# A change to a kernel

A Trainium2 kernel in Tile for eight cores. Each change is traced through the code before it is run; then its result is given, and at the end why.

## The inputs

From the reference program:

~~~python
kernel_name = 'mk_audio_tower_d1_tok_audfeat2048_r4_b63ad5'
~~~

The reference program's inputs, by name, type and shape, before any split over the cores:

~~~text
x: bfloat16 [128, 375, 64]
L0_tok_W: bfloat16 [1024, 512]
L0_tok_b: bfloat16 [512]
L0_tok_g1: bfloat16 [1024]
L0_tok_b1: bfloat16 [1024]
L0_tok_g2: bfloat16 [512]
L0_tok_b2: bfloat16 [512]
L0_attn_Wq: bfloat16 [512, 16, 128]
L0_attn_Wk: bfloat16 [512, 4, 128]
L0_attn_Wv: bfloat16 [512, 4, 128]
L0_attn_Wo: bfloat16 [2048, 512]
L0_ffn_gate_w: bfloat16 [512, 8]
L0_ffn_w1: bfloat16 [8, 512, 448]
L0_ffn_w2: bfloat16 [8, 448, 512]
L0_ffn_w3: bfloat16 [8, 512, 448]
L0_ffn_sw1: bfloat16 [512, 448]
L0_ffn_sw2: bfloat16 [448, 512]
L0_ffn_sw3: bfloat16 [512, 448]
L0_ffn_expert_bias: bfloat16 [8]
~~~

## The kernel

This version passes the check below.

~~~python
from contextlib import ExitStack
from concourse import mybir
from concourse.dve_ops import TENSOR_MUL_SAT
import concourse.bass as bass
from concourse.masks import make_identity
from concourse.replica_groups import get_cc_xor_peer_info
F32 = mybir.dt.float32
F32R = mybir.dt.float32r
F16 = mybir.dt.float16
I32 = mybir.dt.int32
ET = mybir.EngineType
BF = mybir.dt.bfloat16
ACT = mybir.ActivationFunctionType
ALU = mybir.AluOpType
AX = mybir.AxisListType
NB = 16
NP = 23
NT = NB * NP
TS = [(0, 128), (128, 128), (256, 112)]
H, G, D = 16, 4, 128
E, HID = 8, 448
KB = 1024
EW = 3584 + 2048
def input_shard_spec():
    return {"x": (("core_a", "core_b", "hbm"), None, None)}
def kernel(tc, ins, outs):
    nc = tc.nc
    out = outs[0]
    x = ins["x"]
    with tc.sbuf_pool(name="wexp", bufs=1) as o1, tc.sbuf_pool(name="ovB", bufs=1) as ob, \
         tc.sbuf_pool(name="ovC", bufs=1) as oc, \
         tc.sbuf_pool(name="wts", bufs=1) as wp, tc.sbuf_pool(name="act", bufs=1) as ap, \
         tc.sbuf_pool(name="tmp", bufs=2) as tp, tc.psum_pool(name="ps", bufs=1) as pp:
        nc.scalar.preload_act_table_set("natural_log_exp_and_others")
        ident = wp.tile([128, 128], BF, name="ident")
        make_identity(nc, ident[:])
        xt = [o1.tile([128, 1024], BF, name=f"xt{i}", offset=2 * KB * i) for i in range(3)]
        wtok = o1.tile([128, 8, 512], BF, name="wtok", offset=6 * KB)
        wr = o1.tile([128, 8, 512], F32R, name="wr", offset=14 * KB)
        xT = o1.tile([128, 8, NT], F32R, name="xT", offset=30 * KB)
        def load_x(q, i, row, b0, nb, p0, np_):
            src = x[b0:b0 + nb, p0 * 16:(p0 + np_) * 16, :].rearrange("b (p i) f -> b p (i f)", i=16)
            dst = xt[i][row:row + nb * np_, :]
            if nb == 1:
                q.dma_start(out=dst, in_=src[0])
            else:
                q.dma_start(out=dst.rearrange("(b p) f -> b p f", p=np_), in_=src)
        vecs = wp.tile([16, 128], BF, name="vecs")
        brow = wp.tile([1, 512], BF, name="brow")
        pieces = []
        for b in range(NB):
            t0 = b * NP
            while t0 < (b + 1) * NP:
                i = t0 // 128
                t1 = min((b + 1) * NP, (i + 1) * 128)
                pieces.append((i, t0 - i * 128, b, 1, t0 - b * NP, t1 - t0))
                t0 = t1
        nc.sync.dma_start(out=vecs[0:8, :], in_=ins["L0_tok_g1"].rearrange("(k p) -> k p", p=128))
        nc.scalar.dma_start(out=vecs[8:16, :], in_=ins["L0_tok_b1"].rearrange("(k p) -> k p", p=128))
        wsrc = ins["L0_tok_W"].rearrange("(k p) h -> p k h", p=128)
        qs = [nc.sync, nc.scalar]
        for j in range(4):
            load_x(qs[j % 2], *pieces[j])
        for j in range(4, 12):
            load_x(nc.gpsimd, *pieces[j])
        for j in range(4):
            (nc.scalar if j == 1 else nc.sync).dma_start(out=wtok[:, 2 * j:2 * j + 2, :], in_=wsrc[:, 2 * j:2 * j + 2, :])
        for j in range(12, len(pieces)):
            load_x(nc.sync, *pieces[j])
        nc.gpsimd.dma_start(out=brow[:], in_=ins["L0_tok_b"].rearrange("(o h) -> o h", o=1))
        bc = o1.tile([128, 2, 512], BF, name="bc", offset=42 * KB)
        for j, nm in enumerate(["L0_tok_g2", "L0_tok_b2"]):
            nc.sync.dma_start(out=bc[:, j, :], in_=ins[nm][:].partition_broadcast(128))
        ebias = wp.tile([128, 8], BF, name="ebias")
        nc.gpsimd.dma_start(out=ebias[:], in_=ins["L0_ffn_expert_bias"][:].partition_broadcast(128))
        wg = wp.tile([128, 4, 8], BF, name="wg")
        nc.gpsimd.dma_start(out=wg[:], in_=ins["L0_ffn_gate_w"].rearrange("(k p) e -> p k e", p=128))
        wk = ob.tile([128, 4, 512], BF, name="wk", offset=0)
        nc.sync.dma_start(out=wk[:], in_=ins["L0_attn_Wk"].rearrange("(k p) h d -> p k (h d)", p=128))
        wv = ob.tile([128, 4, 512], BF, name="wv", offset=4 * KB)
        nc.sync.dma_start(out=wv[:], in_=ins["L0_attn_Wv"].rearrange("(k p) h d -> p k (h d)", p=128))
        wq = [oc.tile([128, 4, 512], BF, name=f"wq{g}", offset=4 * g * KB) for g in range(G)]
        qsrc = ins["L0_attn_Wq"].rearrange("(k p) h d -> p k (h d)", p=128)
        for g in range(G):
            nc.sync.dma_start(out=wq[g][:], in_=qsrc[:, :, g * 512:(g + 1) * 512])
        wo = [ob.tile([128, 4, 512], BF, name=f"wo{g}", offset=(8 + 4 * g) * KB) for g in range(G)]
        osrc = ins["L0_attn_Wo"].rearrange("(h p) c -> p h c", p=128)
        for g in range(G):
            nc.sync.dma_start(out=wo[g][:], in_=osrc[:, 4 * g:4 * g + 4, :])
        def load_ffn(t, s1, s3, s2):
            a = t[:, 0:3584].rearrange("p (k c) -> p k c", k=4)
            c = t[:, 3584:EW].rearrange("p (k c) -> p k c", k=4)
            s1 = s1.rearrange("(k p) h -> p k h", p=128)
            s3 = s3.rearrange("(k p) h -> p k h", p=128)
            nc.sync.dma_start(out=a[:, :, 0:384], in_=s1[:, :, 0:384])
            nc.sync.dma_start(out=a[:, :, 512:896], in_=s3[:, :, 0:384])
            nc.sync.dma_start(out=a[:, :, 384:448], in_=s3[:, :, 384:448])
            nc.sync.dma_start(out=a[:, :, 448:512], in_=s1[:, :, 384:448])
            nc.sync.dma_start(out=c[:, 0:3, :], in_=s2[0:384, :].rearrange("(k p) c -> p k c", p=128))
            nc.sync.dma_start(out=c[0:64, 3, :], in_=s2[384:448, :])
        wsh = wp.tile([128, EW], BF, name="wsh")
        load_ffn(wsh[:], ins["L0_ffn_sw1"], ins["L0_ffn_sw3"], ins["L0_ffn_sw2"])
        identF = wp.tile([128, 128], F32, name="identF")
        nc.vector.tensor_copy(identF[:], ident[:])
        ones = wp.tile([128, 128], BF, name="ones")
        nc.vector.memset(ones[:], 1.0)
        eps6 = wp.tile([128, 1], F32, name="eps6")
        nc.vector.memset(eps6[:], 1e-6)
        eps5 = wp.tile([128, 1], F32, name="eps5")
        nc.vector.memset(eps5[:], 1e-5)
        lnsc = wp.tile([128, 1], F32, name="lnsc")
        nc.vector.memset(lnsc[:], -0.5 * 4.852030263919617)
        iota8 = wp.tile([128, 3, 8], F32, name="iota8")
        nc.gpsimd.iota(iota8[:], pattern=[[0, 3], [1, 8]], base=0, channel_multiplier=0,
                       allow_small_or_imprecise_dtypes=True)
        wgr = wp.tile([128, 4, 8], F32R, name="wgr")
        tri = wp.tile([128, 128], BF, name="tri")
        nc.gpsimd.memset(tri[:], 1.0)
        nc.gpsimd.affine_select(tri[:], tri[:], pattern=[[1, 128]], compare_op=ALU.is_gt, fill=0.0, base=0,
                                channel_multiplier=-1)
        ones8 = wp.tile([128, 8], F32, name="ones8")
        nc.vector.memset(ones8[:], 1.0)
        slotid = wp.tile([128, 6], F32, name="slotid")
        nc.gpsimd.iota(slotid[:], pattern=[[128, 6]], base=0, channel_multiplier=1, allow_small_or_imprecise_dtypes=True)
        rsel = wp.tile([2, 2, 128], F32R, name="rsel")
        nc.gpsimd.tensor_copy(rsel[:], identF[0:2, 0:2].unsqueeze(2).to_broadcast([2, 2, 128]))
        def rstd_of(var, eps, P, nm):
            r = tp.tile([128, 1], F32, name="rs_" + nm, tag="rstd", bufs=6)
            nc.scalar.activation(r[:P], var, ACT.Ln, bias=eps[:P])
            nc.scalar.activation(r[:P], r[:P], ACT.Exp, scale=-0.5)
            return r
        def stats(src_chunks, P):
            nch = len(src_chunks)
            st = tp.tile([128, nch, 6], F32, name="st", tag=f"st{nch}", bufs=3)
            for j, s in enumerate(src_chunks):
                nc.vector.bn_stats(st[:P, j, :], s)
            mv = tp.tile([128, 2], F32, name="mv", tag="mv", bufs=6)
            nc.vector.bn_aggr(mv[:P], st[:P])
            return mv
        def neg_mean_rstd(mv, r, P):
            nb = tp.tile([128, 1], F32, name="nb", tag="nb", bufs=4)
            nc.vector.tensor_scalar(nb[:P], mv[:P, 0:1], r[:P], -1.0, ALU.mult, ALU.mult)
            return nb
        h1 = [ap.tile([128, 512], F32, name=f"h1_{i}") for i in range(3)]
        OC = 16 * KB
        xqT = oc.tile([128, 4, NT], BF, name="xqT", offset=OC)
        xqP = oc.tile([128, 4, NB, 32], BF, name="xqP", offset=OC + 3 * KB)
        kT = oc.tile([128, G, NT], BF, name="kT", offset=OC + 7 * KB)
        vt = oc.tile([128, 4, 512], BF, name="vt", offset=OC + 10 * KB)
        PB = 55 * KB
        oT = oc.tile([128, H, NT], BF, name="oT", offset=OC + 14 * KB)
        gb = wp.tile([128, 16], F32, name="gb")
        gbr = o1.tile([128, 8, 128], BF, name="gbr", offset=49 * KB)
        nc.vector.memset(gbr[:], 0.0)
        pick1 = wp.tile([1, 128], BF, name="pick1")
        nc.vector.memset(pick1[:], 0.0)
        nc.vector.memset(pick1[:, 1:2], 1.0)
        cs = o1.tile([2, 512], F32R, name="cs", offset=47 * KB)
        mstack = ExitStack()
        mstack.enter_context(tc.manual_schedule(engines={ET.PE, ET.DVE, ET.Activation}))
        warm = o1.tile([128, 512], BF, name="warm", offset=60 * KB)
        nc.vector.memset(warm[:], 0.0)
        pwm = pp.tile([128, 512], F32, name="pwm", tag="mm", bufs=4)
        for j in range(10):
            nc.tensor.matmul(pwm[:], warm[:, 0:128], warm[:], start=True, stop=True)
        pv_ = pp.tile([128, 16], BF, name="pvec", tag="mm", bufs=4)
        nc.tensor.transpose(pv_[:], vecs[:], ident[0:16, 0:16])
        nc.vector.tensor_copy(gb[:], pv_[:])
        nc.vector.tensor_copy(gbr[:, :, 0:2], pv_[:].rearrange("p (t k) -> p k t", t=2))
        mx_, ep_ = {}, {}
        ptrs = {}
        def xt_t(i, q):
            t0, P = TS[i]
            ptr = pp.tile([128, 4, 128], BF, name="ptr", tag="mm", bufs=4)
            for k in range(4):
                nc.tensor.transpose(ptr[:, k, :P], xt[i][:P, (4 * q + k) * 128:(4 * q + k + 1) * 128], ident[:P, :P])
            ptrs[i, q] = ptr
        def xt_e(i, q):
            t0, P = TS[i]
            fn = nc.vector.tensor_copy if (i, q) == (0, 0) else nc.scalar.copy
            fn(xT[:, 4 * q:4 * q + 4, t0:t0 + P], ptrs[i, q][:, :, :P])
        def emit_stats(i):
            t0, P = TS[i]
            mv = stats([xt[i][:P, 0:512], xt[i][:P, 512:1024]], P)
            ms = tp.tile([128, 2], F32, name="ms", tag="ms", bufs=3)
            nc.vector.tensor_scalar_mul(ms[:P, 0:1], mv[:P, 0:1], -1.0)
            epb = tp.tile([128, 1], F32, name="epb", tag="epb", bufs=3)
            nc.vector.tensor_scalar(epb[:P], mv[:P, 1:2], 1e-6, 1e-6, ALU.add, ALU.mult)
            ep_[i] = epb
            mx_[i] = (ms, mv)
        def emit_std(i):
            t0, P = TS[i]
            ms, mv = mx_[i]
            nc.scalar.activation(ms[:P, 1:2], mv[:P, 1:2], ACT.Ln, bias=eps6[:P])
            nc.scalar.activation(ms[:P, 1:2], ms[:P, 1:2], ACT.Exp, scale=0.5)
            mx_[i] = ms
        def emit_al(i):
            t0, P = TS[i]
            pm = pp.tile([2, 128], F32, name="pm", tag="mm", bufs=4)
            nc.tensor.transpose(pm[:, :P], mx_[i][:P, :], identF[:P, :P])
            al = tp.tile([2, 128], F32R, name="al", tag="al", bufs=3)
            nc.vector.tensor_copy(al[:, :P], pm[:, :P])
            mx_[i] = al
        def conv(k):
            if k == 7:
                nc.gpsimd.tensor_scalar(wr[:, k, :], wtok[:, k, :], gb[:, k:k + 1], None, ALU.mult)
            elif k in (1, 3, 5):
                nc.vector.tensor_scalar_mul(wr[:, k, :], wtok[:, k, :], gb[:, k:k + 1])
            else:
                nc.scalar.activation(wr[:, k, :], wtok[:, k, :], ACT.Copy, scale=gb[:, k:k + 1])
        pcs = pp.tile([128, 512], F32, name="pcs", tag="S")
        pw = [pp.tile([128, 512], F32, name=f"ps{i}", tag=f"wo{i}") for i in range(3)]
        def mm_tok(i, k):
            t0, P = TS[i]
            nc.tensor.matmul(pw[i][:P], xT[:, k, t0:t0 + P], wr[:, k, :], start=(k == 0), stop=False)
        def aug(i):
            t0, P = TS[i]
            nc.tensor.matmul(pw[i][:P], mx_[i][:, :P], cs[:], start=False, stop=True)
        mvs, rr, xqs = {}, {}, {}
        def st_a(i):
            t0, P = TS[i]
            mv = stats([pw[i][:P]], P)
            r = tp.tile([128, 1], F32, name="rs_b", tag="rstd", bufs=6)
            nc.scalar.activation(r[:P], mv[:P, 1:2], ACT.Ln, bias=ep_[i][:P])
            nc.scalar.activation(r[:P], r[:P], ACT.Exp, scale=-0.5)
            mvs[i], rr[i] = mv, r
        hhs = {}
        pts = {}
        def st_h(i):
            t0, P = TS[i]
            hh = o1.tile([128, 512], F32, name=f"hh{i}", offset=(51 + 2 * i) * KB)
            nc.vector.scalar_tensor_tensor(hh[:P], pw[i][:P], mvs[i][:P, 0:1], bc[:P, 0, :], ALU.subtract, ALU.mult)
            hhs[i] = hh
        def st_g(i):
            t0, P = TS[i]
            nc.vector.scalar_tensor_tensor(h1[i][:P], hhs[i][:P], rr[i][:P], bc[:P, 1, :], ALU.mult, ALU.add)
        def st_c(i):
            t0, P = TS[i]
            mv = stats([h1[i][:P]], P)
            rr[i] = rstd_of(mv[:P, 1:2], eps5, P, "c")
            mvs[i] = mv
        def st_n(i):
            t0, P = TS[i]
            xq = o1.tile([128, 512], BF, name=f"xq{i}", offset=(57 + i) * KB)
            if i < 1:
                nb = neg_mean_rstd(mvs[i], rr[i], P)
                nc.scalar.activation(xq[:P], h1[i][:P], ACT.Identity, bias=nb[:P], scale=rr[i][:P])
            else:
                nc.vector.tensor_scalar(xq[:P], h1[i][:P], mvs[i][:P, 0:1], rr[i][:P], ALU.subtract, ALU.mult)
            pt2 = pp.tile([128, 4, 128], BF, name="pt2", tag="mm", bufs=4)
            for k in range(4):
                nc.tensor.transpose(pt2[:, k, :P], xq[:P, k * 128:(k + 1) * 128], ident[:P, :P])
            pts[i] = pt2
        def st_e(i):
            t0, P = TS[i]
            nc.scalar.copy(xqT[:, :, t0:t0 + P], pts[i][:, :, :P])
        h2 = h1
        xfT = oc.tile([128, 4, NT], BF, name="xfT", offset=0)
        xfB = oc.tile([128, 3, 512], BF, name="xfB", offset=9 * KB)
        xfR = oc.tile([128, 4, 384], F32R, name="xfR", offset=3 * KB)
        def mm_bank():
            return pp.tile([128, 512], F32, name="mmb", tag="mm", bufs=4)
        pso = [None] * 3
        def emit_res(i):
            t0, P = TS[i]
            pso[i] = pp.tile([128, 512], F32, name=f"pso{i}", tag=f"wo{i}", bufs=1)
            nc.tensor.matmul(pso[i][:P], identF[:P, :P], h1[i][:P], start=True, stop=False)
        def csum(k):
            nc.tensor.matmul(pcs[:], gbr[:, k, :], wtok[:, k, :], start=(k == 0), stop=False)
        warmb = pwm
        def idle(n):
            for _ in range(n):
                nc.tensor.matmul(warmb[:], warm[:, 0:128], warm[:], start=True, stop=True)
        for q in range(2):
            xt_t(0, q)
            xt_e(0, q)
        idle(4)
        conv(0)
        conv(1)
        emit_stats(0)
        conv(2)
        conv(3)
        for k in range(4):
            csum(k)
            mm_tok(0, k)
        emit_std(0)
        conv(4)
        conv(5)
        conv(6)
        conv(7)
        emit_stats(1)
        for k in range(4, 8):
            csum(k)
        emit_al(0)
        nc.tensor.matmul(pcs[:], pick1[:], brow[:], start=False, stop=True)
        nc.scalar.copy(cs[:], pcs[0:2, :])
        emit_std(1)
        emit_stats(2)
        for k in range(4, 8):
            mm_tok(0, k)
        aug(0)
        xt_t(1, 0)
        xt_e(1, 0)
        xt_t(1, 1)
        xt_e(1, 1)
        st_a(0)
        emit_al(1)
        xt_t(2, 0)
        xt_e(2, 0)
        mm_tok(1, 0)
        mm_tok(1, 1)
        xt_t(2, 1)
        xt_e(2, 1)
        st_h(0)
        emit_std(2)
        for k in range(2, 8):
            mm_tok(1, k)
        aug(1)
        st_g(0)
        for k in range(4):
            mm_tok(2, k)
        st_c(0)
        st_a(1)
        st_h(1)
        emit_al(2)
        for k in range(4, 8):
            mm_tok(2, k)
        aug(2)
        emit_res(0)
        st_n(0)
        st_g(1)
        st_c(1)
        emit_res(1)
        st_e(0)
        st_a(2)
        st_n(1)
        st_e(1)
        st_h(2)
        st_g(2)
        st_c(2)
        idle(2)
        nc.gpsimd.memset(xqP[:, :, :, NP:32], 0.0)
        ks = []
        pkb = [mm_bank() for _ in range(2)]
        KR = o1.tile([128, G, NT], BF, name="KR", offset=60 * KB)
        KSQ = o1.tile([128, G, NT], BF, name="KSQ", offset=63 * KB)
        ks = [(KR[:, g, :], KSQ[:, g, :]) for g in range(G)]
        def k_mm(g, dst, c0, c1):
            for k in range(4):
                nc.tensor.matmul(dst, wk[:, k, g * 128:(g + 1) * 128], xqT[:, k, c0:c1], start=(k == 0), stop=(k == 3))
        kp = [pkb[g // 2][:, 256 * (g % 2):256 * (g % 2) + 256] for g in range(G)]
        k_mm(0, kp[0], 0, 256)
        k_mm(1, kp[1], 0, 256)
        k_mm(2, kp[2], 0, 256)
        k_mm(3, kp[3], 0, 256)
        def bank(p):
            return p[:, 0:512].rearrange("p (g c) -> p g c", g=2)
        nc.scalar.copy(KR[:, 0:2, 0:256], bank(pkb[0]))
        nc.scalar.activation(KSQ[:, 0:2, 0:256], bank(pkb[0]), ACT.Square)
        st_n(2)
        nc.vector.tensor_copy(KR[:, 2:4, 0:256], bank(pkb[1]))
        nc.vector.tensor_mul(KSQ[:, 2:4, 0:256], KR[:, 2:4, 0:256], KR[:, 2:4, 0:256])
        st_e(2)
        nc.gpsimd.tensor_copy(xqP[:, :, :, 0:NP], xqT[:].rearrange("p k (b t) -> p k b t", t=NP))
        emit_res(2)
        pk2 = mm_bank()
        for g in range(G):
            k_mm(g, pk2[:, 112 * g:112 * g + 112], 256, NT)
        nc.vector.tensor_copy(KR[:, :, 256:NT], pk2[:, 0:448].rearrange("p (g c) -> p g c", g=4))
        nc.scalar.activation(KSQ[:, :, 256:NT], KR[:, :, 256:NT], ACT.Square)
        mstack.close()
        prob = [o1.tile([92, NB, 32], BF, name=f"prob{g}", offset=PB + g * KB) for g in range(G)]
        for g in range(G):
            nc.gpsimd.memset(prob[g][:], 0.0)
        wx = {}
        def load_expert(e):
            wx[e] = o1.tile([128, EW], BF, name=f"wx{e}", offset=11 * e * KB)
            nc.gpsimd.memset(wx[e][64:128, EW - 512:EW], 0.0)
            load_ffn(wx[e][:], ins["L0_ffn_w1"][e], ins["L0_ffn_w3"][e], ins["L0_ffn_w2"][e])
        for e in (6, 7, 0, 1, 2, 3, 4):
            load_expert(e)
        mstack = ExitStack()
        mstack.enter_context(tc.manual_schedule(engines={ET.PE, ET.DVE, ET.Activation}))
        rks = {}
        def k2a(g):
            kr, ksq = ks[g]
            pks = pp.tile([128, 512], F32, name="pks", tag="S", bufs=1)
            nc.tensor.matmul(pks[:, :NT], ones[:], ksq, start=True, stop=True)
            rk = tp.tile([128, NT], F32, name="rk", tag="rk", bufs=2)
            nc.scalar.activation(rk[:], pks[:, :NT], ACT.Ln, bias=eps6[:], scale=1.0 / 128)
            nc.scalar.activation(rk[:], rk[:], ACT.Exp, scale=-0.5)
            rks[g] = rk
        def k2b(g):
            nc.vector.tensor_mul(kT[:, g, :], ks[g][0], rks[g][:])
        def emit_v(bb):
            pvv = mm_bank()
            for k in range(4):
                nc.tensor.matmul(pvv[:], xqP[:, k, 4 * bb:4 * bb + 4, :], wv[:, k, :], start=(k == 0), stop=(k == 3))
            nc.scalar.copy(vt[:, bb, :], pvv[:])
        st_ = {}
        def emit_q(g, hh_):
            if hh_ == 0:
                st_["q", g] = (tp.tile([128, NB, 4, NP], BF, name="qT", tag="qT"),
                               tp.tile([128, NB, 4, NP], BF, name="qsq", tag="qsq"))
            qT, qsq = st_["q", g]
            pq = mm_bank()
            for k in range(4):
                nc.tensor.matmul(pq[:, :NT], wq[g][:, k, hh_ * 128:(hh_ + 1) * 128], xqT[:, k, :NT],
                                 start=(k == 0), stop=(k == 3))
            pqv = pq[:, :NT].rearrange("p (b t) -> p b t", t=NP)
            if hh_ == 0 or (g == 0 and hh_ == 2):
                nc.vector.tensor_copy(qT[:, :, hh_, :], pqv)
            else:
                nc.scalar.copy(qT[:, :, hh_, :], pqv)
        def emit_qsq(g):
            qT, qsq = st_["q", g]
            nc.vector.tensor_mul(qsq[:], qT[:], qT[:])
        def s_mm(g):
            qT, qsq = st_["q", g]
            pS = pp.tile([92, 512], F32, name="pS", tag="S", bufs=1)
            S = pS[:, 0:NT].rearrange("p (b t) -> p b t", t=NP)
            pr = pS[:, NT:NT + NB]
            for b in range(NB):
                nc.tensor.matmul(S[:, b, :], qT[:, b], kT[:, g, b * NP:(b + 1) * NP],
                                 start=True, stop=True)
            for b in range(NB):
                nc.tensor.matmul(pr[:, b:b + 1], qsq[:, b], ones[:, 0:1], start=True, stop=True)
            rq = tp.tile([92, NB], F32, name="rq", tag="rq")
            nc.scalar.activation(rq[:], pr, ACT.Ln, bias=eps6[:92], scale=1.0 / 128)
            nc.scalar.activation(rq[:], rq[:], ACT.Exp, bias=lnsc[:92], scale=-0.5)
            st_["S", g] = (S, rq)
        def s_max(g):
            S, rq = st_["S", g]
            mx = tp.tile([92, NB], F32, name="mx", tag="mx")
            nc.vector.reduce_max(mx[:], S, axis=AX.X)
            sc = tp.tile([92, NB, NP], F32, name="sc", tag="sc")
            nc.vector.tensor_sub(sc[:], S, mx[:].unsqueeze(2).to_broadcast([92, NB, NP]))
            st_["s", g] = sc
        def s_exp(g):
            sc, (S, rq) = st_["s", g], st_["S", g]
            nc.vector.tensor_mul(sc[:], sc[:], rq[:].unsqueeze(2).to_broadcast([92, NB, NP]))
            nc.scalar.activation(sc[:], sc[:], ACT.Exp)
        def emit_p(g):
            sc = st_["s", g]
            sm = tp.tile([92, NB], F32, name="sm", tag="sm")
            nc.vector.reduce_sum(sm[:], sc[:], axis=AX.X)
            nc.vector.reciprocal(sm[:], sm[:])
            nc.vector.tensor_mul(prob[g][:, :, 0:NP], sc[:], sm[:].unsqueeze(2).to_broadcast([92, NB, NP]))
        def emit_t(g):
            pT = pp.tile([128, 4, 92], BF, name="pT", tag="mm", bufs=4)
            for bb in range(4):
                nc.tensor.transpose(pT[:, bb, :], prob[g][:, 4 * bb:4 * bb + 4, :], ident[:92, :92])
            PT = tp.tile([128, 4, 92], BF, name="PT", tag="PT")
            nc.vector.tensor_copy(PT[:], pT[:])
            st_["t", g] = PT
        def emit_pv(g):
            PT = st_["t", g]
            for j in range(4):
                po = mm_bank()
                for bb in range(4):
                    nc.tensor.matmul(po[:, bb * 92:(bb + 1) * 92],
                                     vt[32 * j:32 * j + NP, bb, g * 128:(g + 1) * 128],
                                     PT[32 * j:32 * j + NP, bb, :], start=True, stop=True)
                dst = oT[:, 4 * g:4 * g + 4, :].rearrange("p h (bb j t) -> p j bb h t", j=4, t=NP)[:, j]
                src = po[:, :NT].rearrange("p (bb h t) -> p bb h t", h=4, t=NP)
                if j % 2:
                    nc.scalar.copy(dst, src)
                else:
                    nc.vector.tensor_copy(dst, src)
        nc.gpsimd.memset(xfB[96:128, 2, :], 0.0)
        def emit_wo(g, i):
            t0, P = TS[i]
            for h in range(4 * g, 4 * g + 4):
                nc.tensor.matmul(pso[i][:P], oT[:, h, t0:t0 + P], wo[g][:, h % 4, :], start=False, stop=(h == H - 1))
        emit_q(0, 0)
        emit_q(0, 1)
        k2a(0)
        emit_q(0, 2)
        k2b(0)
        k2a(1)
        emit_q(0, 3)
        emit_qsq(0)
        k2b(1)
        emit_v(0)
        k2a(2)
        emit_q(1, 0)
        k2b(2)
        emit_q(1, 1)
        k2a(3)
        emit_q(1, 2)
        k2b(3)
        emit_q(1, 3)
        s_mm(0)
        emit_v(1)
        s_max(0)
        emit_v(2)
        emit_qsq(1)
        s_exp(0)
        emit_v(3)
        emit_p(0)
        s_mm(1)
        emit_q(2, 0)
        s_max(1)
        emit_t(0)
        emit_q(2, 1)
        emit_q(2, 2)
        emit_pv(0)
        s_exp(1)
        emit_q(2, 3)
        emit_qsq(2)
        emit_q(3, 0)
        emit_p(1)
        emit_q(3, 1)
        s_mm(2)
        emit_q(3, 2)
        s_max(2)
        emit_t(1)
        emit_q(3, 3)
        emit_pv(1)
        emit_qsq(3)
        s_exp(2)
        emit_wo(0, 0)
        emit_p(2)
        s_mm(3)
        s_max(3)
        emit_wo(0, 1)
        s_exp(3)
        emit_wo(0, 2)
        emit_t(2)
        emit_wo(1, 0)
        emit_p(3)
        emit_pv(2)
        emit_wo(1, 1)
        emit_t(3)
        emit_wo(1, 2)
        emit_pv(3)
        load_expert(5)
        mine = oc.tile([128, 3, 512], BF, name="mine", offset=12 * KB)
        nc.gpsimd.memset(mine[96:128, 2, :], 0.0)
        every = ob.tile([128, 8, 3, 512], BF, name="every", offset=0)
        s12b = oc.tile([128, 2, NT], F16, name="s12b", offset=3 * KB)
        iota1 = oc.tile([128, NT], F16, name="iota1", offset=6 * KB)
        hS = oc.tile([128, 4, NT], BF, name="hS", offset=OC)
        slF = [oc.tile([128, 4, NT], BF, name=f"slF{i}", offset=OC + (3 + 3 * i) * KB) for i in range(2)]
        htF = [oc.tile([128, 4, NT], BF, name=f"htF{i}", offset=OC + (9 + 3 * i) * KB) for i in range(2)]
        yTc = [oc.tile([128, 3 * NT], BF, name=f"yTc{c}", offset=OC + 15 * KB + 6 * NT * c) for c in range(4)]
        nc.vector.tensor_copy(wgr[:], wg[:])
        mvs, rr, xfs = {}, {}, {}
        def ln_a(i):
            t0, P = TS[i]
            mvs[i] = stats([pso[i][:P]], P)
        def ln_r(i):
            t0, P = TS[i]
            rr[i] = rstd_of(mvs[i][:P, 1:2], eps5, P, "d")
        def ln_b(i):
            t0, P = TS[i]
            xf = tp.tile([128, 512], F32, name="xf", tag="hh", bufs=2)
            nc.vector.tensor_scalar(xf[:P], pso[i][:P], mvs[i][:P, 0:1], rr[i][:P], ALU.subtract, ALU.mult)
            nc.gpsimd.tensor_copy(xfB[:P, i, :], xf[:P])
            xfs[i] = xf
        ptx = {}
        def ln_t(i, pt2):
            t0, P = TS[i]
            p4 = pt2[:].rearrange("p (k t) -> p k t", k=4)
            for k in range(4):
                nc.tensor.transpose(p4[:, k, :P], xfs[i][:P, k * 128:(k + 1) * 128], identF[:P, :P])
            ptx[i] = p4[:, :, :P]
        def keep_warm(n, out):
            for _ in range(n):
                nc.tensor.matmul(out[:], ones[:], wsh[:, 0:512], start=True, stop=True)
        a_sh = wsh[:, 0:3584].rearrange("p (k c) -> p k c", k=4)
        SC = (0, 512, 128, 640, 256, 768, 384)
        def shared_mm(dsts, c0, c1, j0=0, j1=7):
            for j, d in list(enumerate(dsts))[j0:j1]:
                for k in range(4):
                    nc.tensor.matmul(d, a_sh[:, k, SC[j]:SC[j] + 128], xfT[:, k, c0:c1], start=(k == 0), stop=(k == 3))
        def shared_silu(dsts, c0, c1, ms=range(4)):
            for m in ms:
                pa = dsts[2 * m]
                if m < 3:
                    nc.scalar.activation(slF[0][:, m, c0:c1], pa, ACT.Silu)
                else:
                    nc.scalar.activation(slF[0][0:64, m, c0:c1], pa[64:128], ACT.Silu)
        def shared_mul(dsts, m, c0, c1):
            if m < 3:
                nc.vector.tensor_mul(hS[:, m, c0:c1], slF[0][:, m, c0:c1], dsts[2 * m + 1])
            else:
                nc.vector.tensor_mul(hS[0:64, m, c0:c1], slF[0][0:64, m, c0:c1], dsts[6][0:64])
        def logits(i):
            for k in range(4):
                nc.tensor.matmul(pl[:, i, :], xfR[:, k, i * 128:(i + 1) * 128], wgr[:, k, :], start=(k == 0), stop=(k == 3))
        emit_wo(2, 0)
        emit_wo(2, 1)
        emit_wo(3, 0)
        ln_a(0)
        ln_r(0)
        nc.scalar.copy(h2[0][:], pso[0][:])
        nc.gpsimd.memset(xfR[:, :, NT:384].bitcast(F32), 0.0)
        emit_wo(3, 1)
        ln_a(1)
        ln_r(1)
        ln_b(0)
        emit_wo(2, 2)
        emit_wo(3, 2)
        ln_b(1)
        ln_t(0, mm_bank())
        nc.scalar.copy(xfT[:, :, 0:128], ptx[0])
        ln_a(2)
        ln_t(1, mm_bank())
        nc.scalar.copy(xfT[:, :, 128:256], ptx[1])
        ln_r(2)
        ln_b(2)
        nc.scalar.copy(xfR[:, :, 0:128], ptx[0])
        nc.scalar.copy(xfR[:, :, 128:256], ptx[1])
        nc.scalar.copy(h2[1][:], pso[1][:])
        bk1b = [mm_bank() for _ in range(4)]
        bk1 = [bk1b[j // 2][:, 256 * (j % 2):256 * (j % 2) + 256] for j in range(7)]
        shared_mm([d[:, 0:128] for d in bk1], 0, 128, 0, 4)
        shared_mm([d[:, 128:256] for d in bk1], 128, 256, 0, 4)
        shared_silu(bk1, 0, 256, (0, 1))
        shared_mm(bk1, 0, 256, 4, 7)
        ln_t(2, pp.tile([128, 512], F32, name="pt2c", tag="wo0"))
        nc.vector.tensor_copy(xfR[:, :, 256:NT], ptx[2])
        shared_silu(bk1, 0, 256, (2, 3))
        nc.scalar.copy(xfT[:, :, 256:NT], ptx[2])
        for m in range(3):
            shared_mul(bk1, m, 0, 256)
        pl = pp.tile([128, 3, 8], F32, name="pl", tag="S")
        for i in range(3):
            logits(i)
        nc.gpsimd.iota(iota1[:], pattern=[[1, NT]], base=1, channel_multiplier=0, allow_small_or_imprecise_dtypes=True)
        bk2b = [pp.tile([128, 512], F32, name=f"bk2{t}", tag=f"wo{t}") for t in range(2)]
        bk2 = [bk2b[j // 4][:, 112 * (j % 4):112 * (j % 4) + 112] for j in range(7)]
        shared_mm(bk2, 256, NT)
        def sm_tile(nm, w=8):
            return tp.tile([128, 3, w], F32, name=nm, tag=nm, bufs=1)
        def b8(t):
            return t[:].to_broadcast([128, 3, 8])
        nm = sm_tile("nm", 1)
        nc.vector.tensor_reduce(nm[:], pl[:], axis=AX.X, op=ALU.max)
        se = sm_tile("se")
        ym = sm_tile("ym")
        nc.vector.scalar_tensor_tensor(ym[:], pl[:], -1.0, b8(nm), ALU.add, ALU.subtract)
        nc.scalar.activation(se[:], ym[:], ACT.Silu)
        nc.scalar.copy(h2[2][:112], pso[2][:112])
        shared_mul(bk1, 3, 0, 256)
        shared_silu(bk2, 256, NT)
        nc.vector.tensor_sub(ym[:], ym[:], se[:])
        nc.vector.reciprocal(ym[:], ym[:])
        nc.vector.tensor_mul(se[:], se[:], ym[:])
        ssum = sm_tile("ssum", 1)
        nc.vector.reduce_sum(ssum[:], se[:], axis=AX.X)
        nc.vector.reciprocal(ssum[:], ssum[:])
        nc.vector.tensor_mul(se[:], se[:], b8(ssum))
        sb_ = sm_tile("sb_")
        nc.vector.tensor_add(sb_[:], se[:], ebias[:].unsqueeze(1).to_broadcast([128, 3, 8]))
        mx8 = sm_tile("mx8")
        ix8 = tp.tile([128, 3, 8], mybir.dt.uint32, name="ix8", tag="ix8", bufs=1)
        for i in range(3):
            nc.vector.max(out=mx8[:, i, :], in_=sb_[:, i, :])
        for i in range(3):
            nc.vector.max_index(out=ix8[:, i, :], in_max=mx8[:, i, :], in_values=sb_[:, i, :])
        oh = tp.tile([128, 2, 3, 8], F32, name="oh", tag="oh", bufs=1)
        nc.vector.tensor_tensor(oh[:], iota8[:].unsqueeze(1).to_broadcast([128, 2, 3, 8]),
                                ix8[:, :, 0:2].rearrange("p i r -> p r i").unsqueeze(3).to_broadcast([128, 2, 3, 8]),
                                ALU.is_equal)
        picks = [oh[:, r] for r in range(2)]
        msk = tp.tile([128, 3, 8], BF, name="msk", tag="msk", bufs=1)
        nc.vector.tensor_add(msk[:], picks[0], picks[1])
        c_sh = wsh[:, 3584:EW].rearrange("p (k c) -> p k c", k=4)
        pys = {}
        def shared_out(i):
            t0, P = TS[i]
            if i == 1:
                py = mm_bank()
            else:
                py = pp.tile([128, 512], F32, name=f"pso_{i}", tag=("wo2", "", "wo0")[i])
            for k in range(4):
                hi = 64 if k == 3 else 128
                nc.tensor.matmul(py[:P], hS[0:hi, k, t0:t0 + P], c_sh[0:hi, k, :], start=(k == 0), stop=(k == 3))
            pys[i] = py
        def shared_add(i):
            t0, P = TS[i]
            nc.vector.tensor_add(h2[i][:P], pys[i][:P], h2[i][:P])
        shared_out(0)
        shared_out(1)
        for m in range(4):
            shared_mul(bk2, m, 256, NT)
        pos = pp.tile([128, 4, 8], F32, name="pos", tag="S")
        for i, (t0, P) in enumerate(TS):
            nc.tensor.matmul(pos[:, 3, :], ones[:P, :], msk[:P, i, :], start=(i == 0), stop=(i == 2))
        for i in range(3):
            for j in range(i + 1):
                Pj = TS[j][1]
                lt = tri if i == j else ones
                nc.tensor.matmul(pos[:, i, :], lt[:Pj, :], msk[:Pj, j, :], start=(j == 0), stop=(j == i))
        shared_out(2)
        ci = tp.tile([128, 16], I32, name="ci", tag="ci", bufs=1)
        nc.gpsimd.memset(ci[:], 0)
        tpos = sm_tile("tpos")
        nc.vector.scalar_tensor_tensor(tpos[:], pos[:, 0:3, :], 1.0, msk[:], ALU.add, ALU.mult)
        nc.vector.tensor_scalar(ci[:, 0:8], pos[:, 3, :], 1.0, None, ALU.max)
        ok = "counts of one core's 368 tokens"
        nvs, bvs = {}, {}
        def counts(et):
            return nc.values_load_multi_w_load_instructions(
                ci[0:1, 0:8], engines=(et,), min_val=1, max_val=NT, skip_runtime_bounds_check_because=ok)[1]
        def bases(et):
            return nc.values_load_multi_w_load_instructions(
                ci[0:1, 8:16], engines=(et,), min_val=0, max_val=2 * NT, skip_runtime_bounds_check_because=ok)[1]
        nvs[ET.PE] = counts(ET.PE)
        nvs[ET.Activation] = counts(ET.Activation)
        for e in range(E):
            nc.scalar.move_shape([nc.scalar.shape_register(e)], [[(1, nvs[ET.Activation][e])]])
        base = tp.tile([128, 8], F32, name="base", tag="base", bufs=1)
        nc.vector.tensor_tensor_scan(base[:], ones8[:], pos[:, 3, :], 0.0, ALU.mult, ALU.add)
        Ps, xss, hts = {}, {}, {}
        def emit_P(e):
            if e < 3:
                Pe, eng = tp.tile([128, 3, NT], BF, name="Pe", tag="hh", bufs=2), nc.vector
            else:
                Pe = wsh[:, 1104 * (e - 3):1104 * (e - 2)].rearrange("p (i n) -> p i n", i=3)
                eng = nc.gpsimd
            for i, (t0, P) in enumerate(TS):
                o_, i_ = Pe[:, i, :], iota1[:]
                if e in (1, 2):
                    o_, i_ = dyn(eng, o_, e), dyn(eng, i_, e)
                eng.tensor_scalar(o_, i_, tpos[:, i, e:e + 1], se[:, i, e:e + 1], ALU.is_equal, ALU.mult)
            Ps[e] = Pe
        def emit_gather(e, full=False):
            Pe = Ps[e]
            def dd(eng, a):
                return a if full else dyn(eng, a, e)
            xs = tp.tile([128, 4, NT], BF, name="xs", tag="qT")
            for c in range(4):
                if full:
                    pgx = pp.tile([128, 512], F32, name="pg0", tag="wo1") if c == 3 else mm_bank()
                elif e >= 2 and c == 3:
                    pgx = spare
                else:
                    pgx = mm_bank()
                for i, (t0, P) in enumerate(TS):
                    nc.tensor.matmul(dd(nc.tensor, pgx[:, :NT]), xfB[:, i, c * 128:(c + 1) * 128],
                                     dd(nc.tensor, Pe[:, i, :]), start=(i == 0), stop=(i == 2))
                nc.scalar.activation(dd(nc.scalar, xs[:, c, :]), dd(nc.scalar, pgx[:, :NT]), ACT.Copy)
            xss[e] = xs
        emit_P(0)
        nc.vector.tensor_copy(ci[:, 9:16], base[:, 0:7])
        nc.vector.tensor_sub(base[:], base[:], pos[:, 3, :])
        shared_add(1)
        bvs[ET.Activation] = bases(ET.Activation)
        emit_gather(0, True)
        nvs[ET.DVE], bvs[ET.DVE] = counts(ET.DVE), bases(ET.DVE)
        have = {(ET.Activation, e) for e in range(E)}
        def dyn(eng, a, e):
            if (eng.engine, e) not in have:
                have.add((eng.engine, e))
                eng.move_shape([eng.shape_register(e)], [[(1, nvs[eng.engine][e])]])
            return a.shape_from_register(eng.shape_register(e))
        emit_P(1)
        emit_gather(1)
        shared_add(0)
        shared_add(2)
        def emit_in(e, m):
            xs = xss[e]
            a = wx[e][:, 0:3584].rearrange("p (k c) -> p k c", k=4)
            sl = slF[e % 2]
            pa = mm_bank()
            cols = [(pa, m * 128)]
            if m < 3:
                pg = mm_bank()
                cols.append((pg, 512 + m * 128))
            for pw, c0 in cols:
                for k in range(4):
                    nc.tensor.matmul(dyn(nc.tensor, pw[:, :NT], e), a[:, k, c0:c0 + 128],
                                     dyn(nc.tensor, xs[:, k, :], e), start=(k == 0), stop=(k == 3))
            ht, big = htF[e % 2], 3.0e38
            r0 = 0 if m < 3 else 64
            R = 128 - r0
            gate = pg if m < 3 else pa
            nc.scalar.activation(dyn(nc.scalar, sl[0:R, m, :], e), dyn(nc.scalar, pa[r0:128, :NT], e), ACT.Silu)
            nc.vector.custom_op(TENSOR_MUL_SAT, out=dyn(nc.vector, ht[0:R, m, :], e), in0=dyn(nc.vector, sl[0:R, m, :], e),
                                in1=dyn(nc.vector, gate[0:R, :NT], e), s0=big, s1=-big)
            hts[e] = ht
        def emit_out(e, c):
            ht = hts[e]
            c2 = wx[e][:, 3584:EW].rearrange("p (k c) -> p k c", k=4)
            yb = spare if e == E - 1 and c == 0 else ytb[c % 3]
            for k in range(4):
                nc.tensor.matmul(dyn(nc.tensor, yb[:, :NT], e), c2[:, k, c * 128:(c + 1) * 128],
                                 dyn(nc.tensor, ht[:, k, :], e), start=(k == 0), stop=(k == 3))
            if c % 2:
                nc.vector.tensor_copy(yTc[c][:, bass.ds(bvs[ET.DVE][e], NT)], yb[:, :NT])
            else:
                nc.scalar.copy(yTc[c][:, bass.ds(bvs[ET.Activation][e], NT)], yb[:, :NT])
        ytb = [pp.tile([128, 512], F32, name=f"ytb{c}", tag=("wo0", "wo1", "wo2")[c]) for c in range(3)]
        spare = pp.tile([128, 512], F32, name="spare", tag="S")
        for t in ytb + [spare]:
            nc.vector.memset(t[:, 256:NT], 0.0)
        for t in htF:
            nc.gpsimd.memset(t[:], 0.0)
        mstack.close()
        PT = []
        def emit_slots():
            sa = sm_tile("sa")
            nc.vector.memset(sa[:], 0.0)
            for i, (t0, P) in enumerate(TS):
                nc.vector.tensor_add(sa[:P, i, :], pos[:P, i, :], base[:P])
            s12 = tp.tile([128, 2, 3], F32, name="s12", tag="s12", bufs=1)
            for r in range(2):
                nc.vector.tensor_mul(picks[r], picks[r], sa[:])
                nc.vector.reduce_sum(s12[:, r, :], picks[r], axis=AX.X)
            psT = pp.tile([2, NT], F32, name="psT", tag="mm", bufs=4)
            for i, (t0, P) in enumerate(TS):
                nc.tensor.transpose(psT[:, t0:t0 + P], s12[:P, :, i], identF[:P, :P])
            s12T = tp.tile([2, NT], F32R, name="s12T", tag="sc")
            nc.vector.tensor_copy(s12T[:], psT[:])
            for r in range(2):
                pb = mm_bank()
                nc.tensor.matmul(pb[:, :NT], rsel[:, r, :], s12T[:], start=True, stop=True)
                nc.vector.tensor_copy(s12b[:, r, :], pb[:, :NT])
        def emit_slot(s_):
                t1 = tp.tile([128, NT], BF, name="t1", tag="PTa", bufs=2)
                nc.vector.tensor_scalar(t1[:], s12b[:, 0, :], slotid[:, s_:s_ + 1], None, ALU.is_equal)
                t2 = tp.tile([128, NT], BF, name="t2", tag="PTb", bufs=6)
                nc.vector.tensor_scalar(t2[:], s12b[:, 1, :], slotid[:, s_:s_ + 1], None, ALU.is_equal)
                nc.vector.tensor_add(t2[:], t2[:], t1[:])
                PT.append(t2)
        for e in range(E):
            if e + 2 < E:
                emit_P(e + 2)
            emit_in(e, 0)
            emit_in(e, 1)
            if e >= 1:
                emit_out(e - 1, 0)
                emit_out(e - 1, 1)
            if 2 <= e < 5:
                emit_slot(2 * e - 4)
            emit_in(e, 2)
            emit_in(e, 3)
            if e >= 1:
                emit_out(e - 1, 2)
                emit_out(e - 1, 3)
            if 2 <= e < 5:
                emit_slot(2 * e - 3)
            if e == 0:
                emit_slots()
            if e + 2 < E:
                emit_gather(e + 2)
        for c in range(4):
            emit_out(E - 1, c)
        ysl = oc.tile([128, 2, 6, 256], BF, name="ysl", offset=0)
        SW = [128] * 5 + [2 * NT - 640]
        def to_slots(h, s0, n, eng):
            pt = pp.tile([128, 2, 256], BF, name="pty", tag="mm", bufs=4)
            w = SW[s0]
            for j in range(n):
                for c in range(2):
                    nc.tensor.transpose(pt[:w, j, c * 128:(c + 1) * 128],
                                        yTc[2 * h + c][:, (s0 + j) * 128:(s0 + j) * 128 + w], ident[:])
            if eng is nc.scalar:
                nc.scalar.copy(ysl[:w, h, s0:s0 + n], pt[:w, 0:n])
            else:
                nc.vector.tensor_copy(ysl[:w, h, s0:s0 + n], pt[:w, 0:n])
        def to_tokens(h, i):
            t0, P = TS[i]
            py = pp.tile([128, 512], F32, name="py", tag=("wo0", "wo1", "wo2", "S", "wo0", "wo1")[3 * h + i])
            for s_ in range(6):
                w = SW[s_]
                nc.tensor.matmul(py[:P, 0:256], PT[s_][:w, t0:t0 + P], ysl[:w, h, s_, :], start=(s_ == 0), stop=(s_ == 5))
            nc.vector.tensor_add(mine[:P, i, h * 256:(h + 1) * 256], py[:P, 0:256], h2[i][:P, h * 256:(h + 1) * 256])
        for h in range(2):
            if h == 0:
                to_slots(0, 0, 2, nc.vector)
                to_slots(0, 2, 2, nc.scalar)
                to_slots(0, 4, 1, nc.vector)
                to_slots(0, 5, 1, nc.scalar)
                to_tokens(0, 0)
                to_tokens(0, 1)
                to_slots(1, 0, 2, nc.vector)
                to_slots(1, 2, 2, nc.scalar)
                to_tokens(0, 2)
                to_slots(1, 4, 1, nc.vector)
                to_slots(1, 5, 1, nc.scalar)
            else:
                for i in range(3):
                    to_tokens(1, i)
        of = out.rearrange("(r b) p c -> r (b p) c", r=8)
        pieces = [(h, i) for h in range(2) for i in range(3)]
        with tc.collective(replica_groups=[list(range(8))], shared_outs=[every[:]], sems=6) as cc:
            for arm in tc.SwitchCoreId([ET.Pool, ET.SP]):
                rank = arm.logical % 8
                if rank != 0:
                    info = get_cc_xor_peer_info(arm.logical, rank, node_id_4=arm.node_id_4)
                    for j, (h, i) in enumerate(pieces):
                        cs = slice(h * 256, (h + 1) * 256)
                        cc.remote_dma(every[:, rank, i, cs], mine[:, i, cs], remote_sem=cc.sems[j],
                                      pid=info.peer_pid, routing_id=info.peer_routing_id,
                                      dma_engine_mask=info.peer_dma_mask)
                else:
                    cc.wait_entry_barrier(synchronizes=[every[:]])
                    need = sum(bin(get_cc_xor_peer_info(arm.logical + r, r, node_id_4=arm.node_id_4).peer_dma_mask).count("1")
                               for r in range(1, 8))
                    nc.sync.dma_start(out=of[0, 0:128, 0:256], in_=mine[:, 0, 0:256])
                    for j, (h, i) in enumerate(pieces):
                        cs = slice(h * 256, (h + 1) * 256)
                        t0, P = TS[i]
                        if j == 1:
                            nc.sync.dma_start(out=of[0, 128:256, 0:256], in_=mine[:, 1, 0:256])
                        if j == 2:
                            nc.sync.dma_start(out=of[0, 256:NT, 0:256], in_=mine[:NT - 256, 2, 0:256])
                        if j == 4:
                            nc.sync.dma_start(out=of[0, 0:256, 256:512].rearrange("(i p) c -> p i c", i=2), in_=mine[:, 0:2, 256:512])
                            nc.sync.dma_start(out=of[0, 256:NT, 256:512], in_=mine[:NT - 256, 2, 256:512])
                        cc.wait_inc(cc.sems[j], need, acquire=[every[:, :, i, cs]])
                        nc.sync.dma_start(out=of[1:8, t0:t0 + P, cs].rearrange("r p c -> p r c"), in_=every[:P, 1:8, i, cs])
~~~

## The check

Each version is built for the chip and then run in the instruction-level simulator with its race detector on. The run must end, and the outputs must be finite and agree with the reference within bounds. A version can fail by a data race, a semaphore race, a deadlock, NaN or inf, wrong values, a read of memory that it has not written, or a refusal by the build. The simulator fills memory that was never written with NaN and refuses most reads of bytes that still belong to an earlier tile. Tile gives a tile its slot at its first write; tiles of one tag take their slots in the order in which the code first writes them, while other ready work may be reordered; a deadlock over slots is found when the kernel is built.

## Change 1, to the kernel above

~~~diff
--- before.py
+++ after.py
@@ -789,6 +789,10 @@
             for k in range(4):
                 nc.tensor.matmul(dyn(nc.tensor, yb[:, :NT], e), c2[:, k, c * 128:(c + 1) * 128],
                                  dyn(nc.tensor, ht[:, k, :], e), start=(k == 0), stop=(k == 3))
+            ybs[e, c] = yb
+        ybs = {}
+        def emit_ev(e, c):
+            yb = ybs[e, c]
             if c % 2:
                 nc.vector.tensor_copy(yTc[c][:, bass.ds(bvs[ET.DVE][e], NT)], yb[:, :NT])
             else:
@@ -799,7 +803,6 @@
             nc.vector.memset(t[:, 256:NT], 0.0)
         for t in htF:
             nc.gpsimd.memset(t[:], 0.0)
-        mstack.close()
         PT = []
         def emit_slots():
             sa = sm_tile("sa")
@@ -810,11 +813,15 @@
             for r in range(2):
                 nc.vector.tensor_mul(picks[r], picks[r], sa[:])
                 nc.vector.reduce_sum(s12[:, r, :], picks[r], axis=AX.X)
+            return s12
+        def emit_slots2(s12):
             psT = pp.tile([2, NT], F32, name="psT", tag="mm", bufs=4)
             for i, (t0, P) in enumerate(TS):
                 nc.tensor.transpose(psT[:, t0:t0 + P], s12[:P, :, i], identF[:P, :P])
             s12T = tp.tile([2, NT], F32R, name="s12T", tag="sc")
             nc.vector.tensor_copy(s12T[:], psT[:])
+            return s12T
+        def emit_slots3(s12T):
             for r in range(2):
                 pb = mm_bank()
                 nc.tensor.matmul(pb[:, :NT], rsel[:, r, :], s12T[:], start=True, stop=True)
@@ -830,25 +837,35 @@
             if e + 2 < E:
                 emit_P(e + 2)
             emit_in(e, 0)
+            if e == 0:
+                s12 = emit_slots()
             emit_in(e, 1)
             if e >= 1:
                 emit_out(e - 1, 0)
                 emit_out(e - 1, 1)
+                emit_ev(e - 1, 0)
+                emit_ev(e - 1, 1)
+            if e == 0:
+                s12T = emit_slots2(s12)
+            emit_in(e, 2)
+            if e == 0:
+                emit_slots3(s12T)
+            emit_in(e, 3)
             if 2 <= e < 5:
                 emit_slot(2 * e - 4)
-            emit_in(e, 2)
-            emit_in(e, 3)
             if e >= 1:
                 emit_out(e - 1, 2)
                 emit_out(e - 1, 3)
+            if e + 2 < E:
+                emit_gather(e + 2)
+            if e >= 1:
+                emit_ev(e - 1, 2)
+                emit_ev(e - 1, 3)
             if 2 <= e < 5:
                 emit_slot(2 * e - 3)
-            if e == 0:
-                emit_slots()
-            if e + 2 < E:
-                emit_gather(e + 2)
         for c in range(4):
             emit_out(E - 1, c)
+            emit_ev(E - 1, c)
         ysl = oc.tile([128, 2, 6, 256], BF, name="ysl", offset=0)
         SW = [128] * 5 + [2 * NT - 640]
         def to_slots(h, s0, n, eng):
@@ -885,6 +902,7 @@
             else:
                 for i in range(3):
                     to_tokens(1, i)
+        mstack.close()
         of = out.rearrange("(r b) p c -> r (b p) c", r=8)
         pieces = [(h, i) for h in range(2) for i in range(3)]
         with tc.collective(replica_groups=[list(range(8))], shared_outs=[every[:]], sems=6) as cc:
~~~

### Trace

1. The hunks, in order.
 - `emit_out` ends after its matmuls with `ybs[e, c] = yb`; a new `emit_ev(e, c)` holds the evacuation of `yb` (tags wo0, wo1, wo2, and S for `spare`) into `yTc[c]`.
 - `mstack.close()` goes from its place after the `htF` memsets to after the `to_slots`/`to_tokens` loop. PE, DVE and Activation stay under `manual_schedule` through the expert loop and the tail.
 - `emit_slots` is cut into three: DVE work returning `s12`; `emit_slots2` (`psT`, tag mm; `s12T`, tag sc); `emit_slots3` (two mm banks, `s12b`).
 - The loop over e is reordered: slot pieces come between the `emit_in` calls of e = 0, the gather comes before the second pair of evacuations, and `emit_slot` moves. The last four outputs each get an `emit_ev`.

2. New names. `ybs = {}` is bound after `def emit_out` but before any call, so the closure finds it. For e = 1, `emit_out(0, 0)` stores `ybs[0, 0]` and `emit_ev(0, 0)` reads it a line or two later; each key (e-1, c) is stored before it is read. For e = 7, the final loop stores and reads each key in one trip. `s12` and `s12T` are bound at e = 0 before use there. No name is missing.

3. Do the delayed evacuations overwrite a `ytb` bank? `yb = spare if e == E - 1 and c == 0 else ytb[c % 3]` gives c = 0,1,2,3 the banks 0,1,2,0. At e = 1: out(0,0) to ytb0, out(0,1) to ytb1, ev 0, ev 1; then out(0,2) to ytb2, out(0,3) to ytb0, the gather, ev 2, ev 3. The second write of ytb0 is emitted after its first read, so Tile records the write-after-read. At e = 2, out(1,0) reuses ytb0 after ev(0,3). A middle trip, e = 4, repeats this. At the end, out(7,0) uses `spare`, whose last gather, e + 2 = 7 at e = 5, was copied out inside that call; out(7,3) uses ytb0 after ev(6,3), and ytb0 is not used by c = 0 there. These reads and writes keep their pairing.

4. The order of writes into `yTc[c]` matters, because each evacuation writes a full NT columns from base e and the next expert overwrites the excess. ev(0,c), ev(1,c), ..., ev(7,c) are still emitted in increasing e, on one engine per c. That ordering survives.

5. Tag mm, four slots, now in a fixed engine order. At e = 0: `emit_in(0,0)` takes two banks, read by the Silu and the `TENSOR_MUL_SAT` in the same call; `emit_in(0,1)` two more; `psT` one, copied at once; `emit_in(0,2)` two; `pb` twice, each copied in its loop trip; `emit_in(0,3)` one; the gather three plus `spare`. Every reader is emitted before the matmul that would need its bank four tiles later. No cycle arises from mm.

6. Tag S has one slot: `pp` has `bufs=1`, and neither `pos` nor `spare` gives another count. The last tiles in order before the loop over e are pl, `pos = pp.tile([128, 4, 8], F32, name="pos", tag="S")`, then `spare = pp.tile([128, 512], F32, name="spare", tag="S")`. Where is the first write of `spare`? It is in `for t in ytb + [spare]: nc.vector.memset(t[:, 256:NT], 0.0)`, on DVE, before the loop over e. That memset can get its slot only when every accessor of `pos` has finished.

7. The accessors of `pos`: the count and rank matmuls, `tpos`, `ci`, the scan into `base`, `nc.vector.tensor_sub(base[:], base[:], pos[:, 3, :])`, all before the memset. One remains, inside `emit_slots`: `nc.vector.tensor_add(sa[:P, i, :], pos[:P, i, :], base[:P])`, three times, on DVE. It is called at e = 0 after `emit_in(0, 0)`, so it is emitted after the memset of `spare`.

8. Can that add be put ahead of the memset? Before the change, `mstack.close()` stood between them, so the adds were outside the manual section and the scheduler was free to place them while the memset lacked its slot; nothing later on DVE in that section stood behind the memset. Now both sit inside the section `tc.manual_schedule(engines={ET.PE, ET.DVE, ET.Activation})`, and DVE follows the written order. The memset waits for the release of `pos`; the release waits for the adds; the adds come behind the memset on DVE. This closes a cycle that holds for any data and any timing.

9. Is there some way out through the other banks? The ytb tiles wait on wo0 (`pso_2`, last read in `shared_add(2)`), wo1 (`pg0`, read in `emit_gather(0, True)`) and wo2 (`pso_0`, read in `shared_add(0)`), all emitted earlier; those three memsets get slots. Only the fourth, `spare`, is stuck. The subtraction in `base` does not replace the read, because `sa` uses `pos[:P, i, :]` for i = 0, 1, 2 directly, with no SBUF copy.

10. Remaining places. `s12T` in tag sc follows attention's `sc` tiles, whose readers are long emitted. `emit_slot(0)` at e = 2 reads `s12b`, written by `emit_slots3` at e = 0. Six `t2` tiles come from e = 2, 3, 4 (0 to 5), matching `bufs=6`, and `to_tokens` reads them afterwards. In the tail, `py` reuses wo0, wo1, wo2 and S after their last evacuations in program order; the second wo0 and wo1 follow the `mine` additions of the first. The moved operations use the same engines and operands as before.

11. Weighing: the evacuation split and the mm banks hold together. The fault met first is the one-slot S tag: a DVE memset of `spare` in fixed order ahead of the last DVE readers of `pos`. It is certain on every schedule and belongs to slot allocation, so the build should report the deadlock before any simulation. The forecast is a deadlock.

Verdict before the run: it deadlocks (chance of passing: 5 in 100).

### Result

The version deadlocked.

~~~text
concourse.bass_interp.DeadlockException: Deadlock detected!
Tile spare_1509 (needed by I-1513, InstMemset from kernel.py::803) is waiting for a slot of tag 'S' of pool 'ps' (bufs=1); all of that tag's slots are held by pos_1314.
If the tiles on a line above must be live at the same time, raise bufs= for their tag or give some of them another tag.
Core 0, ins I-1518, InstRegisterMove from kernel.py::758 deadlocked waiting for instruction I-1513, InstMemset from kernel.py::803 to start in instruction I-1518
Core 0, ins I-1519, InstMoveShape from kernel.py::758 deadlocked waiting for instruction I-1518, InstRegisterMove from kernel.py::758 to start in instruction I-1519
Core 0, ins I-1520, InstTensorScalarPtr from kernel.py::728 deadlocked waiting for instruction I-1519, InstMoveShape from kernel.py::758 to start in instruction I-1520
Core 0, ins I-1521, InstTensorScalarPtr from kernel.py::728 deadlocked waiting for instruction I-1520, InstTensorScalarPtr from kernel.py::728 to start in instruction I-1521
Core 0, ins I-1521, InstTensorScalarPtr from kernel.py::728 deadlocked waiting for instruction I-1519, InstMoveShape from kernel.py::758 to start in instruction I-1521
Core 0, ins I-1522, InstTensorScalarPtr from kernel.py::728 deadlocked waiting for instruction I-1521, InstTensorScalarPtr from kernel.py::728 to start in instruction I-1522
Core 0, ins I-1538, InstRegisterMove from kernel.py::758 deadlocked waiting for instruction I-1522, InstTensorScalarPtr from kernel.py::728 to start in instruction I-1538
Core 0, ins I-1539, InstMoveShape from kernel.py::758 deadlocked waiting for instruction I-1538, InstRegisterMove from kernel.py::758 to start in instruction I-1539
Core 0, ins I-1540, InstCustomDveAnt from kernels/tile_own
~~~

## Trying a fix

Step 8 found it: `spare_1509`, wanted by memset I-1513 (line 803), waits for tag 'S', held by `pos_1314`; I-1518 queues behind it. The repair must put `spare`'s first write after the `sa` adds and before `emit_gather(2)`, keeping the fixed order.

~~~diff
--- before.py
+++ after.py
@@ -800,5 +800,5 @@
         ytb = [pp.tile([128, 512], F32, name=f"ytb{c}", tag=("wo0", "wo1", "wo2")[c]) for c in range(3)]
         spare = pp.tile([128, 512], F32, name="spare", tag="S")
-        for t in ytb + [spare]:
+        for t in ytb:
             nc.vector.memset(t[:, 256:NT], 0.0)
         for t in htF:
@@ -840,4 +840,5 @@
             if e == 0:
                 s12 = emit_slots()
+                nc.vector.memset(spare[:, 256:NT], 0.0)
             emit_in(e, 1)
             if e >= 1:
~~~

On DVE the last reads of `pos` now precede the memset, so tag S can pass to `spare`. Its first matmul is in `emit_gather(2)`, emitted later at e = 0, so the zeros still land first. The three ytb memsets stay put. No bank or tile is added. The remaining risk is a second fault in the longer fixed section, such as another slot wait or register pressure; the mm, qT and wo tags show no cycle. Chance of passing: 86 in 100.

The patched version passed the check.

The pass confirms that the late first write of `spare` cures the slot cycle; the patched version was not run on a chip. Evacuation split and longer section stay; only the early place of one memset goes. "before `emit_gather(2)`" is not a need: the gathers copy only `dyn` columns, and by the printed lines the zeros of `spare` are first read in `emit_ev(7, 0)`. Calling `emit_slots` before the old memset should break the same cycle, but that was not run.

## Why change 1 failed

A one-slot tag passes to its next tile only after the last access, read or write, of the previous one, and a manual section keeps each listed engine in written order. The messages show both: the memset waits for the slot that `pos_1314` holds, and the later DVE instructions wait behind the memset. Before the change the section closed ahead of the loop, so the late `sa` adds were not bound behind the memset. The build stops while the instructions are being ordered, so no program exists and nothing reaches a chip.

The trace in hindsight. The forecast of the trace was right, and by the true cause: steps 6 to 8 decided it and hold. The mm count of step 5 stands too: e = 0 takes 2 + 2 + 1 + 2 + 2 + 1 + 3 = 13 mm tiles, each read within its own call. The patched version keeps the delayed evacuations and the order of `yTc` writes of steps 3, 4 and 10, and its pass agrees with those steps.

To carry over. When a manually ordered section is extended over more code, list for each tag the first write of the next tile and the last accesses of the tile whose slot it takes. If such an access is written later on the same ordered engine, or depends on any instruction that must follow that first write, and all of that tag's slots are held in this way, the build deadlocks. With one slot the tile to look at is the one just before.
